# Softplus correction term of the decoder kernel moved from GpSimd to the Vector engine

A Trainium2 kernel in raw Bass, reviewed for correctness before it was run.

## The reference

~~~python
import numpy as np
import jax
import jax.numpy as jnp
def _softmax(x, axis=-1):
    return jax.nn.softmax(x, axis=axis)
def _gelu(x):
    return jax.nn.gelu(x, approximate=True)
def _silu(x):
    return jax.nn.silu(x)
def _sigmoid(x):
    return jax.nn.sigmoid(x)
def _layernorm(x, axis=-1, eps=1e-05):
    m = jnp.mean(x, axis=axis, keepdims=True)
    v = jnp.var(x, axis=axis, keepdims=True)
    return (x - m) / jnp.sqrt(v + eps)
def _scatter_add(tgt, idx, src, axis=0):
    return tgt.at[idx].add(src)
def _segment_sum(src, seg, n):
    return jax.ops.segment_sum(src, seg, n)
kernel_name = 'mk_decoder_postln_d1_seqx_r8_ba56e5'
def setup_inputs(seed: int=0):
    np.random.seed(seed)
    _w = jnp.asarray
    def _rec_inputs():
        import jax
        import jax.numpy as jnp
        _rk = jax.random.key(seed)
        x = -0.0002928 + 1 * jax.random.normal(jax.random.fold_in(_rk, 1), (16, 128, 128), jnp.float32)
        _lenS = 128 - jax.random.randint(jax.random.fold_in(_rk, 7), (16,), 0, max(1, 128 // 4) + 1, jnp.int32)
        _lenS2 = 128 - jax.random.randint(jax.random.fold_in(_rk, 8), (16,), 0, max(1, 128 // 4) + 1, jnp.int32)
        _ctx_1024P = jax.random.normal(jax.random.fold_in(_rk, 11), (16, 16, 128), jnp.float32)
        _ctx_1024c = jax.random.dirichlet(jax.random.fold_in(_rk, 511), 0.3 * jnp.ones((16,), jnp.float32), (16, 128))
        _ctx_1024t = jnp.einsum('bsk,bkd->bsd', _ctx_1024c, _ctx_1024P)
        _ctx_1024t = _ctx_1024t * jax.lax.rsqrt(jnp.mean(jnp.square(_ctx_1024t)) + 1e-12) * 0.953939
        ctx_1024 = -1.39393e-06 + 0.999914 * (_ctx_1024t + 0.3 * jax.random.normal(jax.random.fold_in(_rk, 611), (16, 128, 128), jnp.float32))
        return (x, ctx_1024)
    x, ctx_1024 = _rec_inputs()
    def _L0_attn_setup():
        import jax, jax.numpy as jnp
        import numpy as np
        CHUNK = 32
        key = jax.random.key(seed)
        ks = jax.random.split(key, 8)
        d_model, d_inner, n_state, dt_rank, k = (128, 256, 16, 64, 3)
        B, L = (2, 128)
        s = 0.02
        return {'x': jax.random.normal(ks[0], (B, L, d_model), jnp.float32), 'W_in': jax.random.normal(ks[1], (2 * d_inner, d_model), jnp.float32) * s, 'b_in': jnp.zeros((2 * d_inner,), jnp.float32), 'conv_w': jax.random.normal(ks[2], (d_inner, 1, k), jnp.float32) * s, 'conv_b': jnp.zeros((d_inner,), jnp.float32), 'W_x': jax.random.normal(ks[3], (dt_rank + 2 * n_state, d_inner), jnp.float32) * s, 'W_dt': jax.random.normal(ks[4], (d_inner, dt_rank), jnp.float32) * s, 'b_dt': jnp.zeros((d_inner,), jnp.float32), 'A_log': jax.random.normal(ks[5], (d_inner, n_state), jnp.float32), 'W_out': jax.random.normal(ks[6], (d_model, d_inner), jnp.float32) * s, 'b_out': jnp.zeros((d_model,), jnp.float32)}
    _L0_attn_all = _L0_attn_setup()
    _L0_attn_in = {k: v for k, v in _L0_attn_all.items() if k in ('W_in', 'b_in', 'conv_w', 'conv_b', 'W_x', 'W_dt', 'b_dt', 'A_log', 'W_out', 'b_out')}
    del _L0_attn_all
    def _L0_xattn_setup():
        import jax, jax.numpy as jnp
        import numpy as np
        B, S, D, H = (2, 256, 128, 16)
        HD = D // H
        key = jax.random.key(seed)
        ks = jax.random.split(key, 7)
        scale = 0.02
        return {'queries': jax.random.normal(ks[0], (B, S, D), dtype=jnp.float32), 'keys': jax.random.normal(ks[1], (B, S, D), dtype=jnp.float32), 'values': jax.random.normal(ks[2], (B, S, D), dtype=jnp.float32), 'Wq': jax.random.normal(ks[3], (D, D), dtype=jnp.float32) * scale, 'Wk': jax.random.normal(ks[4], (D, D), dtype=jnp.float32) * scale, 'Wv': jax.random.normal(ks[5], (D, D), dtype=jnp.float32) * scale, 'Wo': jax.random.normal(ks[6], (D, D), dtype=jnp.float32) * scale}
    _L0_xattn_all = _L0_xattn_setup()
    _L0_xattn_in = {k: v for k, v in _L0_xattn_all.items() if k in ('Wq', 'Wk', 'Wv', 'Wo')}
    del _L0_xattn_all
    def _L0_ffn_setup():
        import jax, jax.numpy as jnp
        import numpy as np
        MANT_BITS = 8
        _PWL_X = jnp.linspace(-4.0, 4.0, 33, dtype=jnp.float32)
        _PWL_Y = 0.5 * _PWL_X * (1.0 + jax.lax.erf(_PWL_X / jnp.sqrt(jnp.float32(2.0))))
        def float2fix(x, mantissa_bits):
            s = jnp.float32(2.0 ** mantissa_bits)
            q = jnp.round(x * s) / s
            return x + jax.lax.stop_gradient(q - x)
        def pwlin_gelu_basic(x, mantissa_bits_in, mantissa_bits_out):
            xq = float2fix(x, mantissa_bits_in)
            y = jnp.interp(xq, _PWL_X, _PWL_Y)
            y = jnp.where(xq > 4.0, xq, jnp.where(xq < -4.0, jnp.float32(0.0), y))
            return float2fix(y, mantissa_bits_out)
        key = jax.random.key(seed)
        k_x, k_w1, k_b1, k_w2, k_b2 = jax.random.split(key, 5)
        dim, ff_dim = (128, 512)
        B, S = (32, 64)
        sc1 = 1.0 / np.sqrt(dim)
        sc2 = 1.0 / np.sqrt(ff_dim)
        return {'x': jax.random.normal(k_x, (B, S, dim), dtype=jnp.float32), 'w1': jax.random.uniform(k_w1, (dim, ff_dim), jnp.float32, -sc1, sc1), 'b1': jax.random.uniform(k_b1, (ff_dim,), jnp.float32, -sc1, sc1), 'w2': jax.random.uniform(k_w2, (ff_dim, dim), jnp.float32, -sc2, sc2), 'b2': jax.random.uniform(k_b2, (dim,), jnp.float32, -sc2, sc2)}
    _L0_ffn_all = _L0_ffn_setup()
    _L0_ffn_in = {k: v for k, v in _L0_ffn_all.items() if k in ('w1', 'b1', 'w2', 'b2')}
    del _L0_ffn_all
    return {'x': x, 'ctx_1024': ctx_1024, 'L0_attn_W_in': _L0_attn_in['W_in'], 'L0_attn_b_in': _L0_attn_in['b_in'], 'L0_attn_conv_w': _L0_attn_in['conv_w'], 'L0_attn_conv_b': _L0_attn_in['conv_b'], 'L0_attn_W_x': _L0_attn_in['W_x'], 'L0_attn_W_dt': _L0_attn_in['W_dt'], 'L0_attn_b_dt': _L0_attn_in['b_dt'], 'L0_attn_A_log': _L0_attn_in['A_log'], 'L0_attn_W_out': _L0_attn_in['W_out'], 'L0_attn_b_out': _L0_attn_in['b_out'], 'L0_xattn_Wq': _L0_xattn_in['Wq'], 'L0_xattn_Wk': _L0_xattn_in['Wk'], 'L0_xattn_Wv': _L0_xattn_in['Wv'], 'L0_xattn_Wo': _L0_xattn_in['Wo'], 'L0_ffn_w1': _L0_ffn_in['w1'], 'L0_ffn_b1': _L0_ffn_in['b1'], 'L0_ffn_w2': _L0_ffn_in['w2'], 'L0_ffn_b2': _L0_ffn_in['b2']}
def reference(x, ctx_1024, L0_attn_W_in, L0_attn_b_in, L0_attn_conv_w, L0_attn_conv_b, L0_attn_W_x, L0_attn_W_dt, L0_attn_b_dt, L0_attn_A_log, L0_attn_W_out, L0_attn_b_out, L0_xattn_Wq, L0_xattn_Wk, L0_xattn_Wv, L0_xattn_Wo, L0_ffn_w1, L0_ffn_b1, L0_ffn_w2, L0_ffn_b2):
    import jax
    import jax.numpy as jnp
    def _L0_attn_ref(x, W_in, b_in, conv_w, conv_b, W_x, W_dt, b_dt, A_log, W_out, b_out):
        import jax, jax.numpy as jnp
        import numpy as np
        CHUNK = 32
        Bsz, L, _ = x.shape
        d_inner, n_state = A_log.shape
        dt_rank = W_dt.shape[1]
        k = conv_w.shape[-1]
        xr = x @ W_in.T + b_in
        xc, res = jnp.split(xr, 2, axis=-1)
        h = jnp.transpose(xc, (0, 2, 1))
        h = jax.lax.conv_general_dilated(h, conv_w, window_strides=(1,), padding=[(k - 1, 0)], dimension_numbers=('NCH', 'OIH', 'NCH'), feature_group_count=d_inner)
        h = h + conv_b[None, :, None]
        u = jax.nn.silu(jnp.transpose(h, (0, 2, 1)))
        xp = u @ W_x.T
        dlt, Bm, Cm = jnp.split(xp, [dt_rank, dt_rank + n_state], axis=-1)
        delta = jax.nn.softplus(dlt @ W_dt.T + b_dt)
        A = -jnp.exp(A_log)
        dA = jnp.exp(jnp.einsum('bld,dn->bldn', delta, A))
        dBu = jnp.einsum('bld,bln,bld->bldn', delta, Bm, u)
        nc = L // CHUNK
        dA_c = dA.reshape(Bsz, nc, CHUNK, d_inner, n_state).transpose(2, 0, 1, 3, 4)
        dBu_c = dBu.reshape(Bsz, nc, CHUNK, d_inner, n_state).transpose(2, 0, 1, 3, 4)
        C_c = Cm.reshape(Bsz, nc, CHUNK, n_state).transpose(2, 0, 1, 3)
        def step(carry, inp):
            a, bu, c = inp
            carry = a * carry + bu
            y = jnp.einsum('bkdn,bkn->bkd', carry, c)
            return (carry, y)
        init = jnp.zeros((Bsz, nc, d_inner, n_state), x.dtype)
        _, ys = jax.lax.scan(step, init, (dA_c, dBu_c, C_c))
        y = ys.transpose(1, 2, 0, 3).reshape(Bsz, L, d_inner)
        y = y * jax.nn.silu(res)
        return y @ W_out.T + b_out
    def _L0_xattn_ref(queries, keys, values, Wq, Wk, Wv, Wo):
        import jax, jax.numpy as jnp
        import numpy as np
        B, S, D, H = (2, 256, 128, 16)
        HD = D // H
        b, s, d = queries.shape
        def proj(x, W):
            y = jnp.einsum('bsd,ed->bse', x, W)
            return y.reshape(b, s, H, HD).transpose(0, 2, 1, 3)
        q = proj(queries, Wq)
        k = proj(keys, Wk)
        v = proj(values, Wv)
        scale = jax.lax.rsqrt(jnp.asarray(HD, dtype=q.dtype))
        scores = jnp.einsum('bhqd,bhkd->bhqk', q, k) * scale
        causal = jnp.tril(jnp.ones((s, s), dtype=bool))
        scores = jnp.where(causal, scores, jnp.asarray(-jnp.inf, dtype=scores.dtype))
        attn = jax.nn.softmax(scores, axis=-1)
        ctx = jnp.einsum('bhqk,bhkd->bhqd', attn, v)
        ctx = ctx.transpose(0, 2, 1, 3).reshape(b, s, d)
        return jnp.einsum('bsd,ed->bse', ctx, Wo)
    def _L0_ffn_ref(x, w1, b1, w2, b2):
        import jax, jax.numpy as jnp
        import numpy as np
        MANT_BITS = 8
        _PWL_X = jnp.linspace(-4.0, 4.0, 33, dtype=jnp.float32)
        _PWL_Y = 0.5 * _PWL_X * (1.0 + jax.lax.erf(_PWL_X / jnp.sqrt(jnp.float32(2.0))))
        def float2fix(x, mantissa_bits):
            s = jnp.float32(2.0 ** mantissa_bits)
            q = jnp.round(x * s) / s
            return x + jax.lax.stop_gradient(q - x)
        def pwlin_gelu_basic(x, mantissa_bits_in, mantissa_bits_out):
            xq = float2fix(x, mantissa_bits_in)
            y = jnp.interp(xq, _PWL_X, _PWL_Y)
            y = jnp.where(xq > 4.0, xq, jnp.where(xq < -4.0, jnp.float32(0.0), y))
            return float2fix(y, mantissa_bits_out)
        h = jnp.einsum('bsd,df->bsf', x, w1) + b1
        h = float2fix(h, MANT_BITS)
        h = pwlin_gelu_basic(h, MANT_BITS, MANT_BITS)
        h = float2fix(h, MANT_BITS)
        out = jnp.einsum('bsf,fd->bsd', h, w2) + b2
        return float2fix(out, MANT_BITS)
    x = _layernorm(x + _L0_attn_ref(x, L0_attn_W_in, L0_attn_b_in, L0_attn_conv_w, L0_attn_conv_b, L0_attn_W_x, L0_attn_W_dt, L0_attn_b_dt, L0_attn_A_log, L0_attn_W_out, L0_attn_b_out), axis=-1)
    x = _layernorm(x + _L0_xattn_ref(x, ctx_1024, ctx_1024, L0_xattn_Wq, L0_xattn_Wk, L0_xattn_Wv, L0_xattn_Wo), axis=-1)
    x = _layernorm(x + _L0_ffn_ref(x, L0_ffn_w1, L0_ffn_b1, L0_ffn_w2, L0_ffn_b2), axis=-1)
    return x
_drawn_inputs = setup_inputs
def setup_inputs(seed=0):
    import zlib
    import numpy as np
    out = dict(_drawn_inputs(seed))
    spreads = {'L0_attn_b_in': (0.0, 0.8),
     'L0_attn_conv_b': (0.0, 0.8),
     'L0_attn_b_dt': (0.0, 0.8),
     'L0_attn_b_out': (0.0, 0.1)}
    factors = {'L0_attn_W_in': 8.0,
     'L0_attn_conv_w': 8.0,
     'L0_attn_W_x': 8.0,
     'L0_attn_W_dt': 8.0,
     'L0_attn_A_log': 8.0,
     'L0_attn_W_out': 8.0,
     'L0_xattn_Wq': 8.0,
     'L0_xattn_Wk': 8.0,
     'L0_ffn_b1': 3.29}
    for name, (base, spread) in spreads.items():
        noise = np.random.default_rng([zlib.crc32(name.encode()), seed]).standard_normal(out[name].shape)
        drawn = base * np.exp(spread * noise) if base else spread * noise
        out[name] = jnp.asarray(drawn.astype(out[name].dtype))
    for name, factor in factors.items():
        out[name] = (out[name] * factor).astype(out[name].dtype)
    return out
~~~

## The kernel before

This version passed the check below.

Parts that the change does not touch are left out, as marked.

~~~python
from contextlib import ExitStack
import concourse.bass as bass
from concourse import mybir
ALU = mybir.AluOpType
ACT = mybir.ActivationFunctionType
AX = mybir.AxisListType
F32 = mybir.dt.float32
BF16 = mybir.dt.bfloat16
PER_PAIR = {
    "xT_loaded": 16, "xtok_loaded": 16, "ctxT_loaded": 16, "out_stored": 16,
    "xc_psum": 1, "xc_sb": 2, "conv_a": 2, "conv_b": 2, "conv_done": 2, "u_ready": 1,
    "res_psum": 1, "gate_ready": 2,
    "xp_psum": 1, "dlt_sb": 1, "bc_sb": 1, "z_psum": 1, "z_used": 4, "e_ready": 1, "w_ready": 1,
    "lnw_ready": 1, "corr_ready": 1, "log1p_ready": 1, "delta_part": 1, "delta_ready": 1, "du_ready": 1,
    "duT_psum": 1, "duT_sb": 1, "c_psum": 1, "c_sb": 1, "c_high": 1, "c_rest": 1, "c_mid": 1, "c_split": 2,
    "decay_ready": 32, "dub_ready": 8, "dbu_psum": 16, "state_ready": 16,
    "cbc_psum": 8, "prod_ready": 16, "half_ready": 8, "y_acc": 8,
    "y_gated": 1, "xbias_ready": 1, "proj_psum": 1,
    "sum1_ready": 1, "stats1": 2, "carried1": 1, "moments1": 2, "lnvar1": 1, "rguess1": 1, "newton1": 2, "rstd1": 1, "x1_ready": 2,
    "x1T_psum": 1, "x1T_sb": 1, "kv_psum": 1, "kT_sb": 1, "v_sb": 1, "q_psum": 1, "q_sb": 1,
    "kbd_ready": 8, "scores_psum": 8, "nmax_ready": 8, "prob_ready": 32,
    "probT_psum": 8, "probT_sb": 8, "pv_psum": 8, "rsum_ready": 1, "ctx_ready": 1,
    "ctxv_psum": 1, "ctxv_sb": 1, "oproj_psum": 1,
    "sum2_ready": 1, "stats2": 2, "carried2": 1, "moments2": 2, "lnvar2": 1, "rguess2": 1, "newton2": 2, "rstd2": 1, "x2_ready": 2,
    "x2T_psum": 1, "x2T_sb": 1, "h_psum": 2, "h_scaled": 4, "h_round": 1, "h_knot": 1, "h_negfrac": 1,
    "gelu_lo": 1, "gelu_hi": 1, "slope_ready": 1, "interp_ready": 1, "gelu_sum": 1, "hq_ready": 1,
    "ffn_psum": 2, "ffn_biased": 1, "ffn_round": 1,
    "sum3_ready": 1, "stats3": 2, "carried3": 1, "moments3": 2, "lnvar3": 1, "rguess3": 1, "newton3": 2, "rstd3": 1, "x3_ready": 2,
}
def decoder_kernel(nc, x, xT, ctxT, WinT, bin_conv, bin_gate, conv_w, conv_b, WxT, WdtT, b_dt, A_log, WoutT,
                   b_out, WqT, WkT, WvT, WoT, w1, b1, w2, b2, ident_in, mask_in, headmask_in, staterows_in,
                   out):
    NB, L, D = x.shape
    P = 128
    NBLK = 2
    DI = NBLK * P
    NST = A_log.shape[2]
    RANK = WdtT.shape[0]
    CHUNK = 32
    PB = 2
    T = PB * L
    NP = NB // PB
    NG = NST // 4
    UNITS = NG * PB
    H, HD = 16, 8
    HG = H // 4
    NF = w1.shape[1] // P
    C3 = 3 * 2 * NST
    SCALE = float(HD) ** -0.5
    EPS = 1e-5
    FIX = 256.0
    RND = 1.5 * 2.0 ** 23
    KNOT = 64.0
    RND_KNOT = RND * KNOT
    assert L == P and D == P and DI == 256 and NP % 2 == 0
    with ExitStack() as ctx:
        def sb(name, shape, dt=F32):
            return ctx.enter_context(nc.sbuf_tensor(name, shape, dt))
        def bank(name):
            return ctx.enter_context(nc.psum_tensor(name, [P, 512], F32))
        S = {n: ctx.enter_context(nc.semaphore(n)) for n in PER_PAIR}
        first_loaded = ctx.enter_context(nc.semaphore("first_loaded"))
        weights_loaded = ctx.enter_context(nc.semaphore("weights_loaded"))
        consts_ready = ctx.enter_context(nc.semaphore("consts_ready"))
        pads_zeroed = ctx.enter_context(nc.semaphore("pads_zeroed"))
        zeros_ready = ctx.enter_context(nc.semaphore("zeros_ready"))
        aexp_ready = ctx.enter_context(nc.semaphore("aexp_ready"))
        def due(name, i, count):
            return i * PER_PAIR[name] + count
        def known(i):
            return isinstance(i, int)
        Win_sb = sb("Win_sb", [P, 2 * DI])
        bconv_in = sb("bconv_in", [P, NBLK])
        bgate_in = sb("bgate_in", [P, NBLK])
        cw_sb = sb("cw_sb", [P, NBLK, 3])
        cb_sb = sb("cb_sb", [P, NBLK])
        Wx_sb = sb("Wx_sb", [P, NBLK, RANK + 2 * NST])
        Wx3_sb = sb("Wx3_sb", [P, NBLK, 3, 2 * NST])
        Wdt_sb = sb("Wdt_sb", [RANK, DI])
# ... lines 80 to 106 left out
        eps_b = sb("eps_b", [P, 1])
        ones_b = sb("ones_b", [P, 1])
        xT_sb = sb("xT_sb", [P, T])
        xtok = sb("xtok", [P, PB, D])
# ... lines 111 to 118 left out
        dlt_sb = sb("dlt_sb", [RANK, T])
        bc = [sb(f"bc{k}", [P, PB, NST]) for k in range(2)]
        az = sb("az", [P, NBLK, T])
        rz = sb("rz", [P, NBLK, T])
        ez = sb("ez", [P, NBLK * T])
        wz = sb("wz", [P, NBLK * T])
        lw = sb("lw", [P, NBLK * T])
        cz = sb("cz", [P, NBLK * T])
        mz = sb("mz", [P, NBLK * T])
        delta = [sb(f"delta{k}", [P, NBLK, T]) for k in range(2)]
        du = sb("du", [P, NBLK, T])
# ... lines 130 to 132 left out
        state = [sb(f"state{k}", [P, NBLK, 4, L]) for k in range(2)]
        csplit = [sb(f"csplit{k}", [C3, T], BF16) for k in range(2)]
        c_all = sb("c_all", [C3, T])
        crest = sb("crest", [C3, T])
# ... lines 137 to 170 left out
        DB = [bank("DB0"), bank("DB1")]
        CB = bank("CB")
        YA = bank("YA")
        SC = [bank("SC0"), bank("SC1")]
        PX = bank("PX")
        PM = bank("PM")
# ... lines 177 to 188 left out
        FIRST_WEIGHTS = 16 * len(first_loads)
        ALL_WEIGHTS = 16 * len(loads)
        CONSTS = 7
        ZEROS = 7
        x_pairs = x.rearrange("(g b) t c -> g t b c", b=PB)
        out_pairs = out.rearrange("(g b) t c -> g t b c", b=PB)
        SLOTS = 3 * UNITS
        ATT = [38 + j + j // 3 for j in range(8)]
# ... lines 197 to 259 left out
        def _(pe):
# ... lines 261 to 271 left out
            def do(step, arg, i, par):
# ... lines 273 to 282 left out
                if step == "cbc":
# ... lines 284 to 289 left out
                    for m in range(4):
                        last = mm(CB[:, m * L:(m + 1) * L], sel_h[:, 4 * ng + m, :], csplit[par][:, b * L:(b + 1) * L],
                                  start=True, stop=True)
                    last.then_inc(S["cbc_psum"], 1)
# ... lines 294 to 345 left out
                if step == "duT":
                    pe.wait_ge(S["du_ready"], due("du_ready", i, 1))
                    if not known(i) or i >= 3:
                        pe.wait_ge(S["x2T_sb"], due("x2T_sb", i - 3, 1))
# ... lines 350 to 459 left out
        def _(act):
            fn = act.activation
            EXP_LN = "natural_log_exp_and_others"
# ... lines 463 to 470 left out
            def do(step, arg, i, par):
                if step == "decay":
                    ng, db, half = arg
                    act.wait_ge(S["delta_ready"], due("delta_ready", i, 1))
                    if not known(i) or i > 0:
                        act.wait_ge(S["state_ready"], due("state_ready", i - 1, 2 * (PB * ng + 1) + db + 1))
# ... lines 477 to 488 left out
                if step == "silu":
# ... lines 490 to 496 left out
                    if not known(i) or i > 0:
                        act.wait_ge(S["du_ready"], due("du_ready", i - 1, 1))
                        act.wait_ge(S["c_psum"], due("c_psum", i - 1, 1))
                    fn(u_sb[:].rearrange("p a t -> p (a t)"), cvc[:].rearrange("p a b t -> p (a b t)"),
# ... lines 501 to 514 left out
                if step == "softplus":
# ... lines 516 to 518 left out
                    if not known(i) or i > 0:
                        act.wait_ge(S["delta_ready"], due("delta_ready", i - 1, 1))
                    for db in range(NBLK):
                        fn(az[:, db, :], PM[:, db * T:(db + 1) * T], ACT.Abs, bias=bdt_sb[:, db:db + 1])\
# ... lines 523 to 526 left out
                    act.wait_ge(S["z_used"], due("z_used", i, 2))
                    fn(ez[:], az[:].rearrange("p a t -> p (a t)"), ACT.Exp, scale=-1.0).then_inc(S["e_ready"], 1)
                if step == "ln":
                    act.wait_ge(S["w_ready"], due("w_ready", i, 1))
                    fn(lw[:], wz[:], ACT.Ln).then_inc(S["lnw_ready"], 1)
                if step == "duT":
                    act.wait_ge(S["duT_psum"], due("duT_psum", i, 1))
# ... lines 534 to 536 left out
                if step == "kv":
                    act.wait_ge(S["kv_psum"], due("kv_psum", i, 1))
                    fn(kT_sb[:], PX[:, 0:T], ACT.Copy).then_inc(S["kT_sb"], 1)
                    fn(vaug[:, :, :, 0:HD], PX[:, T:2 * T].rearrange("p (b h e) -> p b h e", b=PB, h=H),
                       ACT.Copy).then_inc(S["v_sb"], 1)
                if step == "x1T":
                    act.wait_ge(S["x1T_psum"], due("x1T_psum", i, 1))
                    fn(x1T_sb[:], PX[:, 0:T], ACT.Copy).then_inc(S["x1T_sb"], 1)
                if step == "q":
                    act.wait_ge(S["q_psum"], due("q_psum", i, 1))
                    fn(q_sb[:], PX[:, 0:T], ACT.Copy, scale=SCALE).then_inc(S["q_sb"], 1)
                if step == "prob":
                    j = arg
                    act.wait_ge(S["nmax_ready"], due("nmax_ready", i, j + 1))
                    for h in range(4):
                        fn(prob[j % 2][:, h, :], SC[j % 2][:, h * L:(h + 1) * L], ACT.Exp,
                           bias=nmax[:, j, h:h + 1]).then_inc(S["prob_ready"], 1)
                if step == "probT":
                    j = arg
                    act.wait_ge(S["probT_psum"], due("probT_psum", i, j + 1))
                    if j >= 2:
                        act.wait_ge(S["pv_psum"], due("pv_psum", i, j - 1))
                    fn(probT[j % 2][:].rearrange("p h q -> p (h q)"), SC[j % 2][:], ACT.Copy).then_inc(S["probT_sb"], 1)
                if step == "ctxvT":
                    act.wait_ge(S["ctxv_psum"], due("ctxv_psum", i, 1))
                    fn(ctxvT[:], PM[:, 0:T], ACT.Copy).then_inc(S["ctxv_sb"], 1)
                if step == "x2T":
                    act.wait_ge(S["x2T_psum"], due("x2T_psum", i, 1))
                    fn(x2T_sb[:], PM[:, 0:T], ACT.Copy).then_inc(S["x2T_sb"], 1)
                if step == "hidden":
                    k = arg
                    act.wait_ge(S["h_psum"], due("h_psum", i, k + 1))
                    for m in range(2):
                        f = 2 * k + m
                        fn(hs[:, f * T:(f + 1) * T], SC[k][:, m * T:(m + 1) * T], ACT.Identity,
                           bias=b1s_sb[:, f:f + 1], scale=FIX).then_inc(S["h_scaled"], 1)
                if step == "gelu":
                    act.wait_ge(S["h_knot"], due("h_knot", i, 1))
                    fn(ga[:], hk[:], ACT.Gelu, bias=g_lo[:, 0:1], scale=1.0 / FIX).then_inc(S["gelu_lo"], 1)
                    fn(gb[:], hk[:], ACT.Gelu, bias=g_hi[:, 0:1], scale=1.0 / FIX).then_inc(S["gelu_hi"], 1)
                    act.preload_act_table_set(EXP_LN)
            run(act, plan(
                *[(6 * (ng - 1) + 3 * db + half, "decay", (ng, db, half))
                  for ng in range(NG) for db in range(NBLK) for half in range(2)],
                (-23, "xc_sb", 0), (-20, "silu", 0), (-16, "dlt", 0), (-14, "softplus", 0), (-12, "ln", 0),
                (-7, "duT", 0), (-5, "c", 0),
                (29, "kv", 0), (33, "rstd", 1), (35, "x1T", 0), (37, "q", 0),
                *[(ATT[j] + 1, "prob", j) for j in range(8)],
                *[(ATT[j] + 2, "probT", j) for j in range(8)],
                (53, "ctxvT", 0), (56, "rstd", 2), (59, "x2T", 0), (61, "hidden", 0), (62, "hidden", 1),
                (63, "gelu", 0), (69, "rstd", 3)), do)
        @block.gpsimd
        def _(gp):
            gp.memset(xcs[:], 0.0).then_inc(pads_zeroed, 1)
            gp.memset(decay[:], 0.0).then_inc(zeros_ready, 1)
            gp.memset(vaug[:], 1.0).then_inc(zeros_ready, 1)
            gp.memset(eps_b[:], EPS).then_inc(zeros_ready, 1)
            gp.memset(zero_h[:], 0.0).then_inc(zeros_ready, 1)
            gp.memset(ones_b[:], 1.0).then_inc(zeros_ready, 1)
            gp.memset(g_lo[:], -RND_KNOT / FIX).then_inc(zeros_ready, 1)
            gp.memset(g_hi[:], (KNOT - RND_KNOT) / FIX).then_inc(zeros_ready, 1)
            gp.wait_ge(weights_loaded, ALL_WEIGHTS)
            gp.wait_ge(zeros_ready, ZEROS)
            def do(step, arg, i, par):
                if step == "softplus":
                    ones = ones_b[:].to_broadcast([P, NBLK * T])
                    gp.wait_ge(S["e_ready"], due("e_ready", i, 1))
                    gp.tensor_tensor(wz[:], ez[:], ones, ALU.add).then_inc(S["w_ready"], 1)
                    gp.wait_ge(S["w_ready"], due("w_ready", i, 1))
                    gp.tensor_tensor(mz[:], wz[:], ones, ALU.subtract).then_inc(S["corr_ready"], 1)
                    gp.wait_ge(S["corr_ready"], due("corr_ready", i, 1))
                    gp.tensor_tensor(cz[:], mz[:], ez[:], ALU.subtract).then_inc(S["log1p_ready"], 1)
                    gp.wait_ge(S["log1p_ready"], due("log1p_ready", i, 1))
                    gp.wait_ge(S["z_used"], due("z_used", i, 4))
                    gp.tensor_tensor(mz[:], rz[:].rearrange("p a t -> p (a t)"), cz[:], ALU.subtract)\
                        .then_inc(S["delta_part"], 1)
                if step == "delta":
                    gp.wait_ge(S["delta_part"], due("delta_part", i, 1))
                    gp.wait_ge(S["lnw_ready"], due("lnw_ready", i, 1))
                    gp.tensor_tensor(delta[par][:].rearrange("p a t -> p (a t)"), mz[:], lw[:], ALU.add)\
                        .then_inc(S["delta_ready"], 1)
                    gp.wait_ge(S["delta_ready"], due("delta_ready", i, 1))
                    gp.wait_ge(S["u_ready"], due("u_ready", i, 1))
                    if not known(i) or i > 0:
                        gp.wait_ge(S["duT_psum"], due("duT_psum", i - 1, 1))
                    gp.tensor_tensor(du[:], delta[par][:], u_sb[:], ALU.mult).then_inc(S["du_ready"], 1)
                if step == "csplit":
                    one = ones_b[0:C3].to_broadcast([C3, T])
                    gp.wait_ge(S["c_sb"], due("c_sb", i, 1))
                    if not known(i) or i >= 2:
                        gp.wait_ge(S["cbc_psum"], due("cbc_psum", i - 2, UNITS))
                    if not known(i) or i > 0:
                        gp.wait_ge(S["c_split"], due("c_split", i - 1, 2))
                    gp.tensor_tensor(csplit[par][:], c_all[:], one, ALU.mult).then_inc(S["c_high"], 1)
                    gp.wait_ge(S["c_high"], due("c_high", i, 1))
                    gp.tensor_tensor(crest[:], c_all[:], csplit[par][:], ALU.subtract).then_inc(S["c_rest"], 1)
                    gp.wait_ge(S["c_rest"], due("c_rest", i, 1))
                    gp.tensor_tensor(cmid[:], crest[:], one, ALU.mult).then_inc(S["c_mid"], 1)
                if step == "half":
                    n = arg
                    gp.wait_ge(S["prod_ready"], due("prod_ready", i, 2 * n + 2))
                    if n >= 2:
                        gp.wait_ge(S["y_acc"], due("y_acc", i, n - 1))
                    elif not known(i) or i > 0:
                        gp.wait_ge(S["y_acc"], due("y_acc", i - 1, n + 7))
                    gp.tensor_tensor(half[n % 2][:], prod[n % 2][:, :, 0:2, :], prod[n % 2][:, :, 2:4, :], ALU.add)\
                        .then_inc(S["half_ready"], 1)
                if step == "dub":
                    n, (ng, b) = arg, divmod(arg, PB)
                    gp.wait_ge(S["duT_sb"], due("duT_sb", i, 1))
                    gp.wait_ge(S["bc_sb"], due("bc_sb", i, 1))
                    if n >= 2:
                        gp.wait_ge(S["dbu_psum"], due("dbu_psum", i, 2 * (n - 2) + 2))
                    elif not known(i) or i > 0:
                        gp.wait_ge(S["dbu_psum"], due("dbu_psum", i - 1, 2 * (n + 6) + 2))
                    gp.tensor_tensor(dub[n % 2][:], duT[par][:, b:b + 1, :].to_broadcast([P, 4, DI]),
                                     bc[par][:, b, 4 * ng:4 * ng + 4].unsqueeze(2).to_broadcast([P, 4, DI]),
                                     ALU.mult).then_inc(S["dub_ready"], 1)
                if step == "xbias":
                    gp.wait_ge(S["xtok_loaded"], due("xtok_loaded", i, 16))
                    if not known(i) or i > 0:
                        gp.wait_ge(S["sum1_ready"], due("sum1_ready", i - 1, 1))
                    gp.tensor_tensor(xbias[:], xtok[:], bout_sb[:].unsqueeze(1).to_broadcast([P, PB, D]),
                                     ALU.add).then_inc(S["xbias_ready"], 1)
                if step == "kbd":
                    b, hg = divmod(arg, HG)
                    gp.wait_ge(S["kT_sb"], due("kT_sb", i, 1))
                    gp.tensor_tensor(kbd[:, b, 4 * hg:4 * hg + 4, :],
                                     kT_sb[:, b * L:(b + 1) * L].unsqueeze(1).to_broadcast([P, 4, L]),
                                     hmask[:, 4 * hg:4 * hg + 4].unsqueeze(2).to_broadcast([P, 4, L]),
                                     ALU.mult).then_inc(S["kbd_ready"], 1)
            run(gp, plan(
                (-13, "softplus", 0), (-11, "delta", 0), (-4, "csplit", 0),
                *[(3 * n - 5, "dub", n) for n in range(UNITS)], *[(3 * n + 3, "half", n) for n in range(UNITS)],
                (24, "xbias", 0), *[(30 + j, "kbd", j) for j in range(8)]), do)
        @block.vector
        def _(ve):
            tt, ts, stt = ve.tensor_tensor, ve.tensor_scalar, ve.scalar_tensor_tensor
            ve.wait_ge(first_loaded, FIRST_WEIGHTS)
            ve.wait_ge(pads_zeroed, 1)
            def constants():
                ve.wait_ge(weights_loaded, ALL_WEIGHTS)
                ts(b1s_sb[:], b1_sb[:], FIX, None, ALU.mult).then_inc(consts_ready, 1)
                ts(b2s_sb[:], b2_sb[:], FIX, None, ALU.mult).then_inc(consts_ready, 1)
                ve.tensor_copy(ident_h[:], ident[:]).then_inc(consts_ready, 1)
                ve.tensor_copy(mask_h[:], mask_f[:].unsqueeze(1).to_broadcast([P, 4, P])).then_inc(consts_ready, 1)
                ve.tensor_copy(Wx3_sb[:],
                               Wx_sb[:, :, RANK:RANK + 2 * NST].unsqueeze(2).to_broadcast([P, NBLK, 3, 2 * NST]))\
                    .then_inc(consts_ready, 1)
                ve.tensor_copy(sel_h[:], srow[:].unsqueeze(2).to_broadcast([C3, NST, P])).then_inc(consts_ready, 1)
                ve.wait_ge(aexp_ready, 1)
                ts(A_sb[:], Aexp_sb[:], -1.0, None, ALU.mult).then_inc(consts_ready, 1)
                ve.wait_ge(zeros_ready, ZEROS)
                ve.wait_ge(consts_ready, CONSTS)
            def moments_of(k, i, src):
                for b in range(PB):
                    ve.bn_stats(stats[k][:, b, :], src[:, b, :]).then_inc(S[f"stats{k}"], 1)
                ve.wait_ge(S[f"stats{k}"], due(f"stats{k}", i, 2))
                ve.memset(wait_carrier[:], 0.0).then_inc(S[f"carried{k}"], 1)
                for b in range(PB):
                    ve.bn_aggr(moments[k][:, b, :], stats[k][:, b, :]).then_inc(S[f"moments{k}"], 1)
            def normalise(k, i, src, dst):
                ve.wait_ge(S[f"rguess{k}"], due(f"rguess{k}", i, 1))
                stt(newt[k][:, 0, :], moments[k][:, :, 1], EPS, rguess[k][:], ALU.add, ALU.mult)\
                    .then_inc(S[f"newton{k}"], 1)
                ve.wait_ge(S[f"newton{k}"], due(f"newton{k}", i, 1))
                stt(newt[k][:, 1, :], newt[k][:, 0, :], -0.5, rguess[k][:], ALU.mult, ALU.mult)\
                    .then_inc(S[f"newton{k}"], 1)
                ve.wait_ge(S[f"newton{k}"], due(f"newton{k}", i, 2))
                stt(rstd[k][:], newt[k][:, 1, :], 1.5, rguess[k][:], ALU.add, ALU.mult).then_inc(S[f"rstd{k}"], 1)
                ve.wait_ge(S[f"rstd{k}"], due(f"rstd{k}", i, 1))
                for b in range(PB):
                    ts(dst[:, b, :], src[:, b, :], moments[k][:, b, 0:1], rstd[k][:, b:b + 1], ALU.subtract,
                       ALU.mult).then_inc(S[f"x{k}_ready"], 1)
            def scan(i, n, db):
                ng, b = divmod(n, PB)
                ve.wait_ge(S["decay_ready"], due("decay_ready", i, 8 * ng + 4 * db + 4))
                if n >= 2:
                    ve.wait_ge(S["prod_ready"], due("prod_ready", i, 2 * (n - 2) + db + 1))
                elif not known(i) or i > 0:
                    ve.wait_ge(S["prod_ready"], due("prod_ready", i - 1, 2 * (n + 6) + db + 1))
                ve.wait_ge(S["dbu_psum"], due("dbu_psum", i, 2 * n + db + 1))
                ve.tensor_tensor_scan(state[n % 2][:, db].rearrange("p a t -> p (a t)"),
                                      decay[:, db, ng, b].rearrange("p a t -> p (a t)"), DB[db][:], 0.0,
                                      ALU.mult, ALU.add).then_inc(S["state_ready"], 1)
            def times_c(i, n, db):
                ve.wait_ge(S["state_ready"], due("state_ready", i, 2 * n + db + 1))
                ve.wait_ge(S["cbc_psum"], due("cbc_psum", i, n + 1))
                if n >= 2:
                    ve.wait_ge(S["half_ready"], due("half_ready", i, n - 1))
                elif not known(i) or i > 0:
                    ve.wait_ge(S["half_ready"], due("half_ready", i - 1, n + 7))
                tt(prod[n % 2][:, db].rearrange("p a t -> p (a t)"), state[n % 2][:, db].rearrange("p a t -> p (a t)"),
                   CB[:], ALU.mult).then_inc(S["prod_ready"], 1)
            def do(step, arg, i, par):
                if step == "csplit":
                    mid, low = slice(2 * NST, 4 * NST), slice(4 * NST, 6 * NST)
                    ve.wait_ge(S["c_mid"], due("c_mid", i, 1))
                    ve.tensor_copy(csplit[par][mid], cmid[mid]).then_inc(S["c_split"], 1)
                    tt(csplit[par][low], crest[low], cmid[low], ALU.subtract).then_inc(S["c_split"], 1)
                if step == "scan":
                    n, db = arg
                    scan(i, n, db)
                if step == "times_c":
                    n, db = arg
                    times_c(i, n, db)
                if step == "conv":
                    for db in range(NBLK):
                        ve.wait_ge(S["xc_sb"], due("xc_sb", i, db + 1))
                        ts(cva[:, db], xcs[:, db, :, 2:L + 2], cw_sb[:, db, 2:3], cb_sb[:, db:db + 1], ALU.mult,
                           ALU.add).then_inc(S["conv_a"], 1)
                    for db in range(NBLK):
                        ve.wait_ge(S["conv_a"], due("conv_a", i, db + 1))
                        stt(cvb[:, db], xcs[:, db, :, 1:L + 1], cw_sb[:, db, 1:2], cva[:, db], ALU.mult,
                            ALU.add).then_inc(S["conv_b"], 1)
                    for db in range(NBLK):
                        ve.wait_ge(S["conv_b"], due("conv_b", i, db + 1))
                        stt(cvc[:, db], xcs[:, db, :, 0:L], cw_sb[:, db, 0:1], cvb[:, db], ALU.mult,
                            ALU.add).then_inc(S["conv_done"], 1)
                    if known(i) and i == 0:
                        constants()
                if step == "bc":
                    ve.wait_ge(S["dlt_sb"], due("dlt_sb", i, 1))
                    ve.wait_ge(S["xp_psum"], due("xp_psum", i, 1))
                    ve.tensor_copy(bc[par][:].rearrange("p b n -> p (b n)"), PM[:, T:T + PB * NST])\
                        .then_inc(S["bc_sb"], 1)
                if step == "gate":
                    ve.wait_ge(S["y_acc"], due("y_acc", i, UNITS))
                    ve.wait_ge(S["gate_ready"], due("gate_ready", i, 2))
                    tt(yg[:].rearrange("p a t -> p (a t)"), YA[:], gate[par][:].rearrange("p a t -> p (a t)"),
                       ALU.mult).then_inc(S["y_gated"], 1)
                if step == "sum1":
                    ve.wait_ge(S["proj_psum"], due("proj_psum", i, 1))
                    ve.wait_ge(S["xbias_ready"], due("xbias_ready", i, 1))
                    tt(sum1[:].rearrange("p b c -> p (b c)"), PX[:, 0:PB * D], xbias[:].rearrange("p b c -> p (b c)"),
                       ALU.add).then_inc(S["sum1_ready"], 1)
                    ve.wait_ge(S["sum1_ready"], due("sum1_ready", i, 1))
                    moments_of(1, i, sum1)
                if step == "x1":
                    normalise(1, i, sum1, x1)
                if step == "max":
                    j = arg
                    ve.wait_ge(S["scores_psum"], due("scores_psum", i, j + 1))
                    ve.tensor_reduce(nmax[:, j, :], SC[j % 2][:].rearrange("p (h k) -> p h k", h=4), AX.X, ALU.max,
                                     negate=True).then_inc(S["nmax_ready"], 1)
                if step == "ctxv":
                    ve.wait_ge(S["pv_psum"], due("pv_psum", i, 8))
                    o = PX[:, 0:PB * H * (HD + 1)].rearrange("p (b h e) -> p b h e", b=PB, h=H)
                    ve.reciprocal(rsum[:], o[:, :, :, HD]).then_inc(S["rsum_ready"], 1)
                    ve.wait_ge(S["rsum_ready"], due("rsum_ready", i, 1))
                    tt(ctxv[:], o[:, :, :, 0:HD], rsum[:].unsqueeze(3).to_broadcast([P, PB, H, HD]),
                       ALU.mult).then_inc(S["ctx_ready"], 1)
                if step == "sum2":
                    ve.wait_ge(S["oproj_psum"], due("oproj_psum", i, 1))
                    tt(sum2[:].rearrange("p b c -> p (b c)"), PM[:, 0:PB * D], x1[:].rearrange("p b c -> p (b c)"),
                       ALU.add).then_inc(S["sum2_ready"], 1)
                    ve.wait_ge(S["sum2_ready"], due("sum2_ready", i, 1))
                    moments_of(2, i, sum2)
                if step == "x2":
                    normalise(2, i, sum2, x2)
                if step == "knots":
                    ve.wait_ge(S["h_scaled"], due("h_scaled", i, 4))
                    ts(hr[:], hs[:], RND, RND, ALU.add, ALU.subtract).then_inc(S["h_round"], 1)
                    ve.wait_ge(S["h_round"], due("h_round", i, 1))
                    ts(hk[:], hr[:], (KNOT - 1) / 2, RND_KNOT, ALU.subtract, ALU.add).then_inc(S["h_knot"], 1)
                if step == "frac":
                    ve.wait_ge(S["h_knot"], due("h_knot", i, 1))
                    stt(hf[:], hk[:], RND_KNOT, hr[:], ALU.subtract, ALU.subtract).then_inc(S["h_negfrac"], 1)
                if step == "slope":
                    ve.wait_ge(S["gelu_hi"], due("gelu_hi", i, 1))
                    tt(gs[:], ga[:], gb[:], ALU.subtract).then_inc(S["slope_ready"], 1)
                if step == "interp":
                    ve.wait_ge(S["slope_ready"], due("slope_ready", i, 1))
                    ve.wait_ge(S["h_negfrac"], due("h_negfrac", i, 1))
                    stt(gb[:], gs[:], FIX / KNOT, hf[:], ALU.mult, ALU.mult).then_inc(S["interp_ready"], 1)
                if step == "hq":
                    ve.wait_ge(S["interp_ready"], due("interp_ready", i, 1))
                    stt(gs[:], ga[:], FIX, gb[:], ALU.mult, ALU.add).then_inc(S["gelu_sum"], 1)
                    ve.wait_ge(S["gelu_sum"], due("gelu_sum", i, 1))
                    ts(hq[:].rearrange("p f t -> p (f t)"), gs[:], RND, RND, ALU.add, ALU.subtract)\
                        .then_inc(S["hq_ready"], 1)
                if step == "sum3":
                    ve.wait_ge(S["ffn_psum"], due("ffn_psum", i, 2))
                    tt(fo[:], PM[:, 0:PB * D].rearrange("p (b c) -> p b c", b=PB),
                       b2s_sb[:].unsqueeze(1).to_broadcast([P, PB, D]), ALU.add).then_inc(S["ffn_biased"], 1)
                    ve.wait_ge(S["ffn_biased"], due("ffn_biased", i, 1))
                    ts(fr[:], fo[:], RND, RND, ALU.add, ALU.subtract).then_inc(S["ffn_round"], 1)
                    ve.wait_ge(S["ffn_round"], due("ffn_round", i, 1))
                    stt(sum3[:], fr[:], 1.0 / FIX, x2[:], ALU.mult, ALU.add).then_inc(S["sum3_ready"], 1)
                    ve.wait_ge(S["sum3_ready"], due("sum3_ready", i, 1))
                    moments_of(3, i, sum3)
                if step == "x3":
                    if not known(i) or i > 0:
                        ve.wait_ge(S["out_stored"], due("out_stored", i - 1, 16))
                    normalise(3, i, sum3, x3)
            run(ve, plan(
                *[(3 * n + db, "scan", (n, db)) for n in range(UNITS) for db in range(NBLK)],
                *[(3 * n + 2 + db, "times_c", (n, db)) for n in range(UNITS) for db in range(NBLK)],
                (-22, "conv", 0), (-16, "bc", 0), (-3, "csplit", 0),
                (27, "gate", 0), (32, "sum1", 0), (34, "x1", 0),
                *[(ATT[j] + 1, "max", j) for j in range(8)],
                (51, "ctxv", 0), (55, "sum2", 0), (57, "x2", 0),
                (62, "knots", 0), (63, "frac", 0), (64, "slope", 0), (65, "interp", 0), (65, "hq", 0),
                (68, "sum3", 0), (70, "x3", 0)), do)
def kernel(**inputs):
    import numpy as np
    import concourse.bacc as bacc
    from concourse import mybir as _mybir
    from concourse.bass_utils import run_bass_kernel_spmd
    g = {k: np.asarray(v) for k, v in inputs.items()}
    P = 128
    def cols(v):
        return v.reshape((v.shape[0] // P, P) + v.shape[1:]).swapaxes(0, 1)
    x, c = g["x"], g["ctx_1024"]
    NB, L, D = x.shape
    H, HD = 16, 8
    arrays = {
        "x": x,
        "xT": x.transpose(2, 0, 1).reshape(D, NB // 2, 2 * L),
        "ctxT": c.transpose(2, 0, 1).reshape(D, NB // 2, 2 * L),
        "WinT": g["L0_attn_W_in"].T,
        "bin_conv": cols(g["L0_attn_b_in"][:256]),
        "bin_gate": cols(g["L0_attn_b_in"][256:]),
        "conv_w": cols(g["L0_attn_conv_w"][:, 0, :]),
        "conv_b": cols(g["L0_attn_conv_b"]),
        "WxT": cols(g["L0_attn_W_x"].T),
        "WdtT": g["L0_attn_W_dt"].T,
        "b_dt": cols(g["L0_attn_b_dt"]),
        "A_log": cols(g["L0_attn_A_log"]),
        "WoutT": cols(g["L0_attn_W_out"].T),
        "b_out": g["L0_attn_b_out"],
        "WqT": g["L0_xattn_Wq"].T,
        "WkT": g["L0_xattn_Wk"].T,
        "WvT": g["L0_xattn_Wv"].T,
        "WoT": g["L0_xattn_Wo"].T,
        "w1": g["L0_ffn_w1"],
        "b1": cols(g["L0_ffn_b1"]),
        "w2": cols(g["L0_ffn_w2"]),
        "b2": g["L0_ffn_b2"],
        "ident": np.eye(P, dtype=np.float32),
        "mask": np.where(np.tril(np.ones((L, L), bool)), 0.0, -1e30).astype(np.float32),
        "headmask": np.repeat(np.eye(H, dtype=np.float32), HD, axis=0),
        "staterows": np.tile(np.concatenate([np.zeros((16, 16)), np.eye(16)]), (3, 1)).astype(np.float32),
    }
    nc = bacc.Bacc("TRN2", target_bir_lowering=False, num_devices=1)
    feed, args = {}, []
    for name, a in arrays.items():
        a = np.ascontiguousarray(a)
        feed[f"in_{name}"] = a
        args.append(nc.dram_tensor(f"in_{name}", a.shape, _mybir.dt.from_np(a.dtype), kind="ExternalInput").ap())
    out = nc.dram_tensor("out_x", x.shape, _mybir.dt.float32, kind="ExternalOutput").ap()
    decoder_kernel(nc, *args, out)
    r = run_bass_kernel_spmd(nc, [feed], core_ids=[0])
    return r.results[0]["out_x"]
~~~

## The change

The softplus step needs `wz = 1 + ez` for the Ln lookup and the rounding correction `cz = (wz - 1) - ez`. Three GpSimd tensor_tensor passes with two waits between them made these. The Vector engine now makes them in two instructions, a `tensor_scalar` add and a fused `scalar_tensor_tensor`, in a new `log1p` step at slot -13. GpSimd keeps only `rz - cz` and the later delta and du work, and the semaphore `log1p_ready` goes away.

~~~diff
--- before.py
+++ after.py
@@ -10,9 +10,9 @@
     "xT_loaded": 16, "xtok_loaded": 16, "ctxT_loaded": 16, "out_stored": 16,
     "xc_psum": 1, "xc_sb": 2, "conv_a": 2, "conv_b": 2, "conv_done": 2, "u_ready": 1,
     "res_psum": 1, "gate_ready": 2,
     "xp_psum": 1, "dlt_sb": 1, "bc_sb": 1, "z_psum": 1, "z_used": 4, "e_ready": 1, "w_ready": 1,
-    "lnw_ready": 1, "corr_ready": 1, "log1p_ready": 1, "delta_part": 1, "delta_ready": 1, "du_ready": 1,
+    "lnw_ready": 1, "corr_ready": 1, "delta_part": 1, "delta_ready": 1, "du_ready": 1,
     "duT_psum": 1, "duT_sb": 1, "c_psum": 1, "c_sb": 1, "c_high": 1, "c_rest": 1, "c_mid": 1, "c_split": 2,
     "decay_ready": 32, "dub_ready": 8, "dbu_psum": 16, "state_ready": 16,
     "cbc_psum": 8, "prod_ready": 16, "half_ready": 8, "y_acc": 8,
     "y_gated": 1, "xbias_ready": 1, "proj_psum": 1,
@@ -598,16 +598,9 @@
             gp.wait_ge(weights_loaded, ALL_WEIGHTS)
             gp.wait_ge(zeros_ready, ZEROS)
             def do(step, arg, i, par):
                 if step == "softplus":
-                    ones = ones_b[:].to_broadcast([P, NBLK * T])
-                    gp.wait_ge(S["e_ready"], due("e_ready", i, 1))
-                    gp.tensor_tensor(wz[:], ez[:], ones, ALU.add).then_inc(S["w_ready"], 1)
-                    gp.wait_ge(S["w_ready"], due("w_ready", i, 1))
-                    gp.tensor_tensor(mz[:], wz[:], ones, ALU.subtract).then_inc(S["corr_ready"], 1)
                     gp.wait_ge(S["corr_ready"], due("corr_ready", i, 1))
-                    gp.tensor_tensor(cz[:], mz[:], ez[:], ALU.subtract).then_inc(S["log1p_ready"], 1)
-                    gp.wait_ge(S["log1p_ready"], due("log1p_ready", i, 1))
                     gp.wait_ge(S["z_used"], due("z_used", i, 4))
                     gp.tensor_tensor(mz[:], rz[:].rearrange("p a t -> p (a t)"), cz[:], ALU.subtract)\
                         .then_inc(S["delta_part"], 1)
                 if step == "delta":
@@ -754,8 +747,13 @@
                         stt(cvc[:, db], xcs[:, db, :, 0:L], cw_sb[:, db, 0:1], cvb[:, db], ALU.mult,
                             ALU.add).then_inc(S["conv_done"], 1)
                     if known(i) and i == 0:
                         constants()
+                if step == "log1p":
+                    ve.wait_ge(S["e_ready"], due("e_ready", i, 1))
+                    ts(wz[:], ez[:], 1.0, None, ALU.add).then_inc(S["w_ready"], 1)
+                    ve.wait_ge(S["w_ready"], due("w_ready", i, 1))
+                    stt(cz[:], wz[:], 1.0, ez[:], ALU.subtract, ALU.subtract).then_inc(S["corr_ready"], 1)
                 if step == "bc":
                     ve.wait_ge(S["dlt_sb"], due("dlt_sb", i, 1))
                     ve.wait_ge(S["xp_psum"], due("xp_psum", i, 1))
                     ve.tensor_copy(bc[par][:].rearrange("p b n -> p (b n)"), PM[:, T:T + PB * NST])\
@@ -831,9 +829,9 @@
                     normalise(3, i, sum3, x3)
             run(ve, plan(
                 *[(3 * n + db, "scan", (n, db)) for n in range(UNITS) for db in range(NBLK)],
                 *[(3 * n + 2 + db, "times_c", (n, db)) for n in range(UNITS) for db in range(NBLK)],
-                (-22, "conv", 0), (-16, "bc", 0), (-3, "csplit", 0),
+                (-22, "conv", 0), (-16, "bc", 0), (-13, "log1p", 0), (-3, "csplit", 0),
                 (27, "gate", 0), (32, "sum1", 0), (34, "x1", 0),
                 *[(ATT[j] + 1, "max", j) for j in range(8)],
                 (51, "ctxv", 0), (55, "sum2", 0), (57, "x2", 0),
                 (62, "knots", 0), (63, "frac", 0), (64, "slope", 0), (65, "interp", 0), (65, "hq", 0),
~~~

## The check

The check is the build for the chip, then a run in the instruction-level simulator with its race detector on. The run must end, and the outputs must be finite and agree with the reference within bounds. The ways it can end:

A. it passes
B. a data race: two accesses to the same memory (SBUF, PSUM or DRAM) that nothing orders, a PSUM bank conflict among them
C. a semaphore race: a wait that different increments can meet, or an increment or clear that is not ordered with a wait and can change what the wait sees
D. deadlock or hang: instructions wait on each other for ever, whether the build finds the cycle, the simulator stops, or the run times out
E. NaN or inf turns up in an output or on the way
F. wrong values: finite, but they differ from the reference by more than the check allows
G. a read of memory that was never written or still holds another tile's data, or an access out of bounds
H. the build refuses the kernel: no space, an operand or instruction that the hardware rules do not allow, or a check of the builder such as low-precision accumulation
I. the chip stops the program with an error

## The review, before the run

**Values.** The old code computed `mz = wz - 1`, then `cz = mz - ez`. The new `stt(cz[:], wz[:], 1.0, ez[:], ALU.subtract, ALU.subtract)` gives `(wz - 1) - ez`, the same order and sign. The kernel already uses that form in `stt(hf[:], hk[:], RND_KNOT, hr[:], ALU.subtract, ALU.subtract)`. Since `ez = exp(-|z|)` lies in [0, 1], `wz` lies in [1, 2] and `wz - 1` is exact in fp32, so fusing changes no bit. `mz = rz - cz` and `delta = mz + lw` are untouched.

**Operands.** `ez`, `wz` and `cz` are all `[P, 512]` fp32 in SBUF and start at partition 0. There is no PSUM operand and no start-quadrant mismatch. `ts(..., 1.0, None, ALU.add)` has the same form as the constants code.

**Order inside one pair.**
- ACT Exp raises `e_ready`, and VE waits for it before reading `ez`.
- VE writes `wz` and raises `w_ready`. VE waits for it before `stt`, so the same-engine read after write has its semaphore. ACT `ln` waits for it too.
- VE writes `cz` and raises `corr_ready`. GpSimd waits for it before `rz - cz`. The `z_used` wait for 4 still guards `rz`.

**Reuse in the next pair.** The new step has no `i - 1` guard, so this is the place that deserves the least trust. Each buffer must be closed through ACT's `act.wait_ge(S["delta_ready"], due("delta_ready", i - 1, 1))`.
- `ez`: VE's last read raises `corr_ready`. GpSimd then goes through `delta_part` to `delta_ready`, and ACT waits for that before the next Abs and Exp.
- `wz`: ACT's Ln raises `lnw_ready`, which GpSimd's delta step waits for. Then `delta_ready`, ACT and the next `e_ready` precede VE's overwrite. VE's own read in `stt` is covered through `corr_ready`.
- `cz`: GpSimd's read raises `delta_part`, awaited before delta. The same chain follows.
- `mz`: it is read by delta, and GpSimd waits for `delta_ready` before `du`, ahead of the next write.
- `lw`: it is read by delta and overwritten only after ACT has seen `delta_ready`.

**Semaphore counts.** `e_ready`, `w_ready`, `corr_ready` and `delta_part` each rise once per pair, matching their PER_PAIR of 1. Each has a single writer: ACT, VE, VE and GpSimd. The two waiters on `w_ready` are harmless because counts only rise. The next increment of each follows the earlier waits through the same chain. `log1p_ready` has no use left in the visible code. `ones` was local to the removed lines, and `ones_b` still serves `csplit`.

**Deadlock.** SLOTS is 24. Modulo 24, ACT softplus is at 10, VE `log1p` at 11, GpSimd softplus at 11, ACT `ln` at 12 and GpSimd delta at 13. Other VE work at slot 11 is `times_c(3, 0)`, which needs `half_ready` of 2, made by GpSimd at slots 3 and 6. VE therefore waits there for nothing that GpSimd does after its own slot-11 wait.

ACT up to slot 10 needs VE only from before slot 11, such as `sum2` at 7 for `rstd` at 8, and `sum1` at 8 for `rstd` at 9. `z_psum` needs the PM bank, which VE leaves with `sum2` at 7 and `bc` at 8. The decay waits look at the previous pair's scans. The same-slot dependence of GpSimd on VE therefore closes no cycle. In the first pair VE runs conv, constants and bc before `log1p`, and none of them needs GpSimd's softplus.

**Register waits.** `e_ready` and `w_ready` have the multiplier and count of `dlt_sb` in `bc`, in the same stage, so VE needs no new kind of wait value.

**Residual risk.** The bodies of `plan` and `run` are not shown, nor is part of the PE code. A hidden use of `log1p_ready` would stop the build, but it was private to GpSimd. An unusual same-slot order would still respect the cross-slot order above.

Chances: A 94%, B 2%, C 1%, D 1%, E 0.3%, F 0.7%, G 0.3%, H 0.6%, I 0.1%.

Forecast: A.

## The result

The version passed the check.

## Which parts matter

Each of these was run through the same check:

- the change without its part at lines 14 to 14 (from `"lnw_ready": 1, "corr_ready": 1, "log1p_ready": 1, "delta_part": 1, "d`) of the kernel before: passed the check
- the change without its part at lines 758 to 758 (from `if step == "bc":`) of the kernel before: deadlocked ("DeadlockException: Deadlock detected! / simulate(): machine quiescent with 19 timeline(s) still parked — deadlock: /   core 0 I-176: parked on SemWait { wait: SyncWait { sync_type: semaphore, id: 123, ant_name: Some("du_ready"), wait_mode: sem_ge_imm, wait_value: Some(1), wait_reg: None }, receive_overhead_ns: 12 }")

## Why

The change moves two producers. `wz` and `cz` leave GpSimd for the Vector engine, which now raises `w_ready` and `corr_ready`. ACT's Ln keeps its wait on `w_ready`. `corr_ready` used to mark the intermediate `wz - 1`; it now marks `cz`, and GpSimd's `rz - cz` relies on it in place of `log1p_ready`.

**The new hand-off carries the pair.** The run without the `log1p` body shows this. The plan entry stays, but nothing then raises `w_ready` or `corr_ready`.
- GpSimd's softplus step stands at -13 in its plan and waits at `gp.wait_ge(S["corr_ready"], due("corr_ready", i, 1))`. Its delta step, which makes `du_ready`, comes after that at -11 and is never reached.
- ACT's `ln` at -12 waits on `w_ready` and also stops.
- The message names a wait for `du_ready` at 1. Of the visible waits, PE's `duT` in the first pair fits. ACT's `silu` reaches that value only in the second pair, behind the `ln` that is already stopped, if the plan keeps slot order.

So PE waits for GpSimd, and GpSimd waits for the Vector step that was left out.

**Same-engine read after write.** `ve.wait_ge(S["w_ready"], due("w_ready", i, 1))` stands between the add that writes `wz` and the `stt` that reads it. Without it, nothing would order the two Vector instructions on `wz` (not run).

**Reuse in the next pair.** The step has no `i - 1` guard, yet all three buffers are covered by ACT's `act.wait_ge(S["delta_ready"], due("delta_ready", i - 1, 1))`, which stands before Abs and Exp.
- `ez`: the last reader is the `stt`. It raises `corr_ready`, GpSimd passes it and later raises `delta_ready`.
- `wz`: the readers are the `stt` and ACT's Ln. Ln raises `lnw_ready`, which GpSimd awaits before delta.
- `cz`: the reader is GpSimd's `rz - cz`, which raises `delta_part`, awaited before delta.

Vector's next write waits for the next `e_ready`, which ACT raises only after that guard. Had delta not waited for `lnw_ready`, delta could read `lw` before Ln had written it (not run).

**No cycle.** In the steady loop `log1p` and GpSimd's softplus both fall at -13 + 24 = 11. Vector's `times_c(3, 0)` is also at slot 11 and needs `half_ready` of 2, made by GpSimd at slots 3 and 6. So none of Vector's visible waits on GpSimd at that slot needs anything that GpSimd makes after its own wait at slot 11; what PE needs is partly hidden. Placing `log1p` behind Vector work that needs this pair's `du` would have closed a cycle (not run).

**Numbers.** `ez` lies between 0 and 1, so `wz` lies between 1 and 2 and `wz - 1` is exact in fp32. Fusing the two subtractions loses nothing, and the order `(wz - 1) - ez` keeps the sign. The reversed sign would add to the rounding error that the term is there to offset; whether the check would notice is not run.

**The dropped name.** The run that kept `log1p_ready` in the table passed too. The unused semaphore did no harm here, and removing it is tidying.

**Not settled.** The bodies of `plan` and `run` and some PE code are left out. The change without its GpSimd part or without its plan entry was not run. No run removes a single reuse guard, so that part of the account rests on reading.

## On a chip

The simulator's pass does not settle speed: the Trainium skill's page "SBUF — State Buffer" says a Vector instruction in a 2-port mode, or one with two SBUF inputs beside a GpSimd read, contends with GpSimd for the shared ports, and whichever starts first blocks the other for its whole length. The new fp32 add may take such a mode and the new `stt` has two SBUF inputs, so overlapping GpSimd work may be held up, or may hold them up. Nothing shown measures this on a chip.

## The review in hindsight

The forecast was right. The deciding step was the reuse check: the new step has no `i - 1` guard, and the review closed `ez`, `wz` and `cz` one by one through ACT's wait on `delta_ready` of the previous pair. The deadlock section then put real slot numbers on the new dependence of GpSimd on Vector and found that the `half_ready` count `times_c(3, 0)` needs is made at earlier slots.

The run without the `log1p` body agrees with the chain traced in the review: no `corr_ready`, so no delta, so no `du_ready`. The pass of the change itself shows that the name had no remaining use, since a lookup of it in `S` would have failed; the run that kept it adds that nothing waits on it.

One gap is small. The slot argument assumes that the hidden `plan` orders steps by slot, and the review named that as residual risk.

## What to carry to other kernels

When a computation moves to another engine, check that every semaphore its consumers still await is raised at the new place: leaving out the new body here parked the machine, and the wait it reported was on `du_ready`, downstream of the missing increments. If the moved step carries no guard of its own against the previous trip, follow each buffer from each of its readers to the semaphore that lets the next write start. Keep a wait between two dependent Vector instructions, since the Trainium skill's page "VectorE: DVE Perf Modes" reports stale reads on trn2 without one.
